# A change to a kernel

A Trainium2 kernel in raw Bass. Each change is traced through the code before it is run; then its result is given, and at the end why.

## The inputs

From the reference program:

~~~python
kernel_name = 'mk_xattn_ffn_d2_seqx_r8_b41c50'
~~~

The reference program's inputs, by name, type and shape:

~~~text
x: float32 [128, 64, 128]
ctx_1024: float32 [128, 64, 128]
L0_xattn_Wq: float32 [128, 128]
L0_xattn_Wk: float32 [128, 128]
L0_xattn_Wv: float32 [128, 128]
L0_xattn_gru_wih: float32 [384, 128]
L0_xattn_gru_whh: float32 [384, 128]
L0_xattn_gru_bih: float32 [384]
L0_xattn_gru_bhh: float32 [384]
L0_xattn_slot_norm_w: float32 [128]
L0_xattn_input_norm_w: float32 [128]
L0_ffn_router_w: float32 [8, 128]
L0_ffn_rg: float32 [8, 128, 512]
L0_ffn_ru: float32 [8, 128, 512]
L0_ffn_rd: float32 [8, 512, 128]
L0_ffn_sg: float32 [128, 1024]
L0_ffn_su: float32 [128, 1024]
L0_ffn_sd: float32 [1024, 128]
L1_xattn_igate_kernel: float32 [384, 8]
L1_xattn_igate_bias: float32 [8]
L1_xattn_fgate_kernel: float32 [384, 8]
L1_xattn_fgate_bias: float32 [8]
L1_ffn_gate_w: float32 [8, 128]
L1_ffn_expert_bias: float32 [8]
L1_ffn_w_up: float32 [8, 176, 128]
L1_ffn_w_down: float32 [8, 128, 176]
L1_ffn_shared_w_up: float32 [176, 128]
L1_ffn_shared_w_down: float32 [128, 176]
~~~

## The kernel

This version passes the check below. Parts that the changes do not touch are left out, as marked.

~~~python
from contextlib import ExitStack
import concourse.bass as bass
from concourse import mybir
ALU = mybir.AluOpType
ACT = mybir.ActivationFunctionType
AX = mybir.AxisListType
F32 = mybir.dt.float32
BF16 = mybir.dt.bfloat16
I32 = mybir.dt.int32
P = 128
BATCH, SLOTS, D = 128, 64, 128
TOKENS = BATCH * SLOTS
TILES = TOKENS // P
CT = 4
CHUNKS = TILES // CT
PAIRS = CHUNKS // 2
ITERS = 3
STEPS = 2 * ITERS
W = CT * P
NE = 8
FILLS = 20
# ... lines 22 to 31 left out
def program(nc, ins, out, stop_after=None):
    with ExitStack() as ctx:
        phase = [ctx]
        def sb(name, shape, dt=F32):
            return phase[-1].enter_context(nc.sbuf_tensor(name, shape, dt))
        def psum(name):
            return ctx.enter_context(nc.psum_tensor(name, [P, 512], F32))
# ... lines 39 to 42 left out
        def lasting_sem(name):
            return ctx.enter_context(nc.semaphore(name))
# ... lines 45 to 53 left out
        identity = sb("identity", [P, P])
# ... lines 55 to 62 left out
        slot_w = sb("slot_w", [P, 1]); input_w = sb("input_w", [P, 1])
        key_fold = sb("key_fold", [P, P])
        value_fold = sb("value_fold", [P, 3 * P])
        router_wT = sb("router_wT", [P, NE])
        x1R = sb("x1R", [P, TILES, D])
        logitR = sb("logitR", [P, TILES, NE])
# ... lines 69 to 77 left out
        phase.append(ctx.enter_context(ExitStack()))
# ... lines 79 to 81 left out
        phase.append(ctx.enter_context(ExitStack()))
# ... lines 83 to 86 left out
        xin = two("xin", [P, CT, D]); xres = two("xres", [P, CT, D]); pin = two("pin", [P, CT, D])
        PT = two("PT", [P, W]); kT = four("kT", [P, W]); vw = four("vw", [P, CT, 3 * P])
# ... lines 89 to 96 left out
        slots_tm = two("slots_tm", [P, CT, D]); x2s = two("x2s", [P, CT, D]); x2Ts = two("x2Ts", [P, W])
# ... lines 98 to 102 left out
        bank_t = [psum("bank_t0"), psum("bank_t1")]
# ... lines 104 to 109 left out
        s_vv = sem("pre_variances"); s_rr = sem("pre_rstd"); s_pn = sem("ctx_normed"); s_xn = sem("x_normed")
        s_fill = sem("transit_filled"); s_drain = sem("transit_drained")
        s_sq = sem("h_squared")
        s_ss = sem("square_sums"); s_rd = sem("slot_rstd_spread"); s_rsb = sem("slot_rstd_copied"); s_cd = sem("column_recip_spread"); s_cb = sem("column_recip_broadcast"); s_s = sem("scores_multiplied"); s_ssv = sem("square_sums_eps"); s_rs = sem("slot_rstd")
        s_sc = sem("scores_scaled"); s_mx = sem("score_max"); s_sub = sem("scores_shifted"); s_e = sem("score_exp")
        s_sum = sem("exp_sums"); s_rec = sem("exp_sum_recip"); s_a = sem("attn_ready")
        s_cs = sem("column_sums"); s_ce = sem("column_sums_eps"); s_cr = sem("column_sums_recip"); s_a2 = sem("attn_normed")
# ... lines 117 to 119 left out
        s_zd = sem("z_times_n"); s_h = sem("h_updated")
        s_x1 = sem("x1_ready"); s_tst = sem("x1_stats"); s_tmv = sem("x1_mean_var"); s_tv = sem("x1_var_eps")
        s_tr2 = sem("x1_rstd"); s_x2 = sem("x2_ready"); s_rv = sem("router_rms_input"); s_rva = sem("router_rms_square")
        s_rx = sem("router_rms"); s_x1c = sem("x1_copied"); s_x2c = sem("x2_copied"); s_x2tc = sem("x2_turned_copied")
# ... lines 124 to 128 left out
        def wait(eng, semaphore, value):
            if not (isinstance(value, int) and value <= 0):
                eng.wait_ge(semaphore, value)
        def number(step):
            i, _, it, b = step
            return STEPS * i + 2 * it + b + 1
        def following(step, steps, last):
            i, p, it, b = step
            at = 2 * it + b + steps
# ... lines 138 to 150 stand in the diff
            with eng.Fori(0, PAIRS // 2 - 1) as u:
                body(2 * u + 1, 1, False, False)
                body(2 * u + 2, 0, False, False)
            body(PAIRS - 1, 1, False, True)
            epilogue()
        def stored_w(sp):
            loads = [(wq[:], ins["L0_xattn_Wq"]), (wk[:], ins["L0_xattn_Wk"]), (wv[:], ins["L0_xattn_Wv"]),
                     (wihT[:], ins["wihT"]), (whhT[:], ins["whhT"]),
                     (gru_b[:, 0:3], ins["bihT"]), (gru_b[:, 3:6], ins["bhhT"]),
                     (slot_w[:], ins["L0_xattn_slot_norm_w"].rearrange("(p o) -> p o", o=1)),
                     (input_w[:], ins["L0_xattn_input_norm_w"].rearrange("(p o) -> p o", o=1)),
                     (router_wT[:], ins["routerT"])]
            for dst, src in loads:
                sp.dma_start(dst, src).then_inc(s_w, 16)
            return 16 * len(loads)
        W_A = 160
        with nc.Block() as block:
            @block.sync
            def _(sp):
                assert stored_w(sp) == W_A
                for b in range(2):
                    sp.dma_start(pin[b][:], ctx_d[b]).then_inc(s_p[b], 16)
                    sp.dma_start(xin[b][:], x_d[b]).then_inc(s_x[b], 16)
# ... lines 174 to 176 left out
                for k in range(NE * CAP // 1024):
                    sp.dma_start(dispatched[1024 * k:1024 * k + 1024].rearrange("(p r) d -> p (r d)", p=P),
                                 zeros).then_inc(s_zero, 16)
# ... lines 180 to 195 stand in the diff
            @block.gpsimd
            def _(pool):
                nc.gpsimd.memset(zeros, 0.0).then_inc(s_zeros, 1)
                nc.gpsimd.memset(identity[:], 1.0).then_inc(s_memset, 1)
# ... lines 200 to 202 left out
                nc.gpsimd.affine_select(out=identity[:], in_=identity[:], compare_op=ALU.is_equal, fill=0.0, base=0,
                                        pattern=[[-1, P]], channel_multiplier=1).then_inc(s_id, 1)
                pool.wait_ge(s_const, 6)
                for k, semaphore in enumerate((s_x1c, s_x2c, s_x2tc)):
                    nc.gpsimd.memset(credit[:, k:k + 1], 0.0).then_inc(semaphore, 2)
                def slot_rstd(step):
                    n, b = number(step), step[3]
                    pool.wait_ge(s_ssv, n)
                    nc.gpsimd.tensor_tensor(rs[b][:], ssv[b][:], minus_half[:, 0:CT], ALU.pow).then_inc(s_rs, 1)
                def input_rstd(i, b):
# ... lines 213 to 216 left out
                    nc.gpsimd.tensor_tensor(pin[b][:], pin[b][:],
                                            rr[b][:, 0:CT].unsqueeze(2).to_broadcast([P, CT, D]),
                                            ALU.mult).then_inc(s_pn, 1)
                def x1_rstd(i, b):
# ... lines 221 to 224 left out
                    nc.gpsimd.tensor_copy(x1R[:, bass.ds((2 * i + b) * CT, CT), :], slots_tm[b][:]).then_inc(s_x1c, 1)
                def x2_kept(i, b):
                    g = 2 * i + b + 1
                    pool.wait_ge(s_rv, g)
                    nc.gpsimd.tensor_tensor(routeR[:, bass.ds((2 * i + b) * CT, CT)], rv[b][:], minus_half[:, 0:CT],
                                            ALU.pow).then_inc(s_rx, 1)
# ... lines 231 to 237 stand in the diff
                    for b in range(2):
                        input_rstd(0, b)
                    for b in range(2):
                        slot_rstd((0, 0, 0, b))
                def body(i, p, first, last):
                    for at in range(STEPS):
# ... lines 244 to 248 left out
                        if first:
                            continue
                        if at in (0, 1):
# ... lines 252 to 259 stand in the diff
                        x1_rstd(PAIRS - 1, b)
                    for b in range(2):
                        x2_kept(PAIRS - 1, b)
                        x2_turned_kept(PAIRS - 1, b)
                pairs_in_turn(pool, prologue, body, epilogue)
            @block.scalar
            def _(act):
                act.wait_ge(s_fold, 2)
                nc.scalar.activation(key_fold[:], bank_t[0][:, 0:P], ACT.Identity, scale=input_w[:, 0:1]).then_inc(s_folded, 1)
                nc.scalar.activation(value_fold[:], bank_t[1][:, 0:3 * P], ACT.Identity,
                                     scale=input_w[:, 0:1]).then_inc(s_folded, 1)
                act.wait_ge(s_folded, 2)
                nc.scalar.activation(gate_bias[:, 3:4], gru_b[:, 2:3], ACT.Identity).then_inc(s_drain, 1)
                nc.scalar.activation(gate_bias[:, 2:3], gru_b[:, 5:6], ACT.Identity, scale=0.5).then_inc(s_drain, 1)
                nc.scalar.activation(act_scratch[:, 0:1], gru_b[:, 0:1], ACT.Identity).then_inc(s_tr, 1)
                nc.scalar.activation(act_scratch[:, 1:2], gru_b[:, 0:1], ACT.Identity).then_inc(s_hnb, 1)
# ... lines 276 to 307 stand in the diff
                def hidden_part(step):
                    act.wait_ge(s_hn, number(step))
                    nc.scalar.activation(hnb[step[3]][:], bank_hn[:], ACT.Identity, bias=gate_bias[:, 2:3],
                                         scale=0.5).then_inc(s_hnb, 1)
                def exponentials(step):
# ... lines 313 to 323 stand in the diff
                    exponentials((0, 0, 0, 0))
                def body(i, p, first, last):
                    for at in range(STEPS):
                        step = (i, p, at // 2, at % 2)
                        n = number(step)
                        other, again = following(step, 1, last), following(step, 2, last)
                        act.wait_ge(s_gr, n)
                        nc.scalar.activation(rgate[:], bank_r[:], ACT.Tanh, bias=gate_bias[:, 0:1],
                                             scale=0.5).then_inc(s_tr, 1)
                        act.wait_ge(s_t2, n + 1)
                        nc.scalar.activation(ngate[:], t1[:], ACT.Tanh, bias=gate_bias[:, 3:4]).then_inc(s_n, 1)
                        act.wait_ge(s_gz, n)
                        nc.scalar.activation(zgate[:], bank_z[:], ACT.Tanh, bias=gate_bias[:, 1:2],
# ... lines 337 to 368 stand in the diff
                nc.vector.memset(batch_ones[:], 0.0).then_inc(s_cleared, 1)
                v.wait_ge(s_cleared, 1)
                nc.vector.memset(batch_ones[0:64, 0:64], 1.0).then_inc(s_const, 1)
                nc.vector.memset(batch_ones[64:128, 64:128], 1.0).then_inc(s_const, 1)
                v.wait_ge(s_id, 1)
                nc.vector.tensor_copy(fold_eye[0:64, :], identity[0:64, 0:64]).then_inc(s_const, 1)
                nc.vector.tensor_copy(fold_eye[64:128, :], identity[64:128, 64:128]).then_inc(s_const, 1)
# ... lines 376 to 385 left out
                def input_stats(i, b):
                    g = 2 * i + b + 1
                    v.wait_ge(s_x[b], 16 * i + 16)
                    for j in range(CT):
                        nc.vector.bn_stats(stats[b][:, CT + j, :], xin[b][:, j, :])
                    v.wait_ge(s_p[b], 16 * i + 16)
                    for j in range(CT):
                        last = nc.vector.bn_stats(stats[b][:, j, :], pin[b][:, j, :])
                    last.then_inc(s_xst, 1)
                    v.wait_ge(s_xst, g)
                    nc.vector.memset(carrier[:], 0.0)
                    for j in range(2 * CT):
                        last = nc.vector.bn_aggr(mv[b][:, j, :], stats[b][:, j, :])
                    last.then_inc(s_xmv, 1)
                    v.wait_ge(s_xmv, g)
                    nc.vector.tensor_tensor(vv[b][:, 0:CT], mv[b][:, 0:CT, 0], mv[b][:, 0:CT, 0], ALU.mult).then_inc(s_pss, 1)
                    v.wait_ge(s_pss, 2 * g - 1)
                    nc.vector.scalar_tensor_tensor(vv[b][:, 0:CT], vv[b][:, 0:CT], RMS_EPS, mv[b][:, 0:CT, 1], ALU.add,
                                                   ALU.add).then_inc(s_pss, 1)
                    v.wait_ge(s_pss, 2 * g)
                    nc.vector.tensor_scalar(vv[b][:, CT:2 * CT], mv[b][:, CT:2 * CT, 1], LN_EPS, None, ALU.add).then_inc(s_vv, 1)
                def input_normed(i, b):
                    g = 2 * i + b + 1
                    v.wait_ge(s_rr, g)
                    for j in range(CT):
                        last = nc.vector.tensor_scalar(xin[b][:, j, :], xin[b][:, j, :], mv[b][:, CT + j, 0:1],
                                                       rr[b][:, CT + j:CT + j + 1], ALU.subtract, ALU.mult)
                    last.then_inc(s_xn, 1)
                def square_sums(step):
                    n, b = number(step), step[3]
                    v.wait_ge(s_ss, n)
                    nc.vector.tensor_scalar(ssv[b][:], bank_s[b][:, 256:256 + CT], 4.0 * D * RMS_EPS, None,
                                            ALU.add).then_inc(s_ssv, 1)
                def slot_rstd_spread(step):
                    n, b = number(step), step[3]
                    v.wait_ge(s_rs, n)
                    nc.vector.tensor_tensor(rs_diag[b][:], fold_eye[:].unsqueeze(1).to_broadcast([P, CT, 64]),
                                            rs[b][:].unsqueeze(2).to_broadcast([P, CT, 64]),
                                            ALU.mult).then_inc(s_rd, 1)
                def shift_scores(step):
                    n, b = number(step), step[3]
# ... lines 427 to 437 left out
                def softmax(step):
                    n, b = number(step), step[3]
# ... lines 440 to 449 left out
                def column_recip(step):
                    n, b = number(step), step[3]
# ... lines 452 to 459 left out
                def context_norm(step):
                    n, b = number(step), step[3]
# ... lines 462 to 467 left out
                def candidate(step):
                    n, b = number(step), step[3]
                    v.wait_ge(s_tr, n + 1)
                    v.wait_ge(s_hnb, n + 1)
                    nc.vector.scalar_tensor_tensor(t1[:], rgate[:], 1.0, hnb[b][:], ALU.add,
                                                   ALU.mult).then_inc(s_t1, 1)
# ... lines 474 to 485 stand in the diff
                    v.wait_ge(s_kp, n)
                    v.wait_ge(s_zd, n)
                    nc.vector.scalar_tensor_tensor(h[b][p][:], kept[:], 0.5, ngate[:], ALU.mult,
# ... lines 489 to 495 stand in the diff
                    for j in range(CT):
                        last = nc.vector.bn_stats(tstats[b][:, j, :], slots_tm[b][:, j, :])
                    last.then_inc(s_tst, 1)
# ... lines 499 to 505 left out
                def x2_normed(i, b):
                    g = 2 * i + b + 1
                    v.wait_ge(s_tr2, g)
                    v.wait_ge(s_x2c, g)
                    for j in range(CT):
                        last = nc.vector.tensor_scalar(x2s[b][:, j, :], slots_tm[b][:, j, :],
                                                       tmv[b][:, j, 0:1], tr[b][:, j:j + 1], ALU.subtract, ALU.mult)
                    last.then_inc(s_x2, 1)
                    nc.vector.tensor_tensor(rv[b][:], tr[b][:], tr[b][:], ALU.mult).then_inc(s_rva, 1)
                    v.wait_ge(s_rva, 2 * g - 1)
                    nc.vector.tensor_tensor(rv[b][:], rv[b][:], tmv[b][:, :, 1], ALU.mult).then_inc(s_rva, 1)
                    v.wait_ge(s_rva, 2 * g)
                    nc.vector.tensor_scalar(rv[b][:], rv[b][:], F32_EPS, None, ALU.add).then_inc(s_rv, 1)
                def prologue():
                    for b in range(2):
                        input_stats(0, b)
                    for b in range(2):
                        input_normed(0, b)
                    for b in range(2):
                        square_sums((0, 0, 0, b))
                    for b in range(2):
                        slot_rstd_spread((0, 0, 0, b))
# ... lines 528 to 530 left out
                    column_recip(begin)
                    context_norm(begin)
                def body(i, p, first, last):
                    for at in range(STEPS):
# ... lines 535 to 563 stand in the diff
                    for b in range(2):
                        x2_normed(PAIRS - 1, b)
                pairs_in_turn(v, prologue, body, epilogue)
            @block.tensor
            def _(pe):
                pe.wait_ge(s_w, W_A)
                pe.wait_ge(s_const, 6)
                pe.wait_ge(s_id, 1)
                nc.tensor.matmul(bank_t[0][:, 0:P], wk[:], wq[:], start=True, stop=True).then_inc(s_fold, 1)
# ... lines 573 to 612 stand in the diff
                    pe.wait_ge(s_sq, n)
                    for j in range(CT):
                        last = nc.tensor.matmul(bank_s[b][:, 256 + j:257 + j], hsq[b][:, j * P:(j + 1) * P], ones1[:],
                                                start=True, stop=True)
                    last.then_inc(s_ss, 1)
                def slot_scores(step):
                    i, p, it, b = step
                    n = number(step)
# ... lines 621 to 623 left out
                    for j in range(CT):
                        for q in range(2):
                            at = j * P + 64 * q
                            last = nc.tensor.matmul(bank_s[b][half(q), 256 + 64 * j:320 + 64 * j],
                                                    kT[b][p][:, at:at + 64], h[b][p][:, at:at + 64], start=True, stop=True)
                    last.then_inc(s_s, 1)
                def hidden_gate(step, gate):
                    i, p, it, b = step
                    bank, weight, read = ((bank_r, 0, s_tr), (bank_z, 1, s_tz), (bank_hn, 2, s_hnb))[gate]
                    pe.wait_ge(read, number(step))
                    last = nc.tensor.matmul(bank[:], whhT[:, weight * P:(weight + 1) * P], h[b][p][:], start=True,
                                            stop=(gate == 2), skip_group_check=True)
                    if gate == 2:
                        last.then_inc(s_hn, 1)
                def column_sums(step):
                    n, b = number(step), step[3]
                    pe.wait_ge(s_a, n)
                    for j in range(CT):
                        last = nc.tensor.matmul(bank_s[b][:, j:j + 1], attn[b][:, j, :], ones1[:], start=True, stop=True)
                    last.then_inc(s_cs, 1)
                def column_spread(step):
                    n, b = number(step), step[3]
                    pe.wait_ge(s_cd, n)
                    nc.tensor.matmul(bank_s[b][:, 0:256], batch_ones[:], cs_diag[b][:].rearrange("p j k -> p (j k)"),
                                     start=True, stop=True).then_inc(s_cb, 1)
                def input_gate(step, gate):
                    i, p, it, b = step
                    n = number(step)
                    bank, done = ((bank_r, s_gr), (bank_z, s_gz), (bank_xn, s_gx))[gate]
                    if gate == 0:
                        pe.wait_ge(s_a2, n)
                    if gate == 2:
                        pe.wait_ge(s_t2, n)
                    for j in range(CT):
                        last = nc.tensor.matmul(bank[:, j * P:(j + 1) * P], vw[b][p][:, j, gate * P:(gate + 1) * P],
                                                attn[b][:, j, :], start=(gate == 2), stop=True,
# ... lines 660 to 670 stand in the diff
                    for gate in (0, 2, 1):
                        hidden_gate(begin, gate)
                    slot_scores(begin)
                    column_sums(begin)
                    column_spread(begin)
                def body(i, p, first, last):
                    for at in range(STEPS):
                        step = (i, p, at // 2, at % 2)
                        other, again = following(step, 1, last), following(step, 2, last)
                        input_gate(step, 0)
                        input_gate(step, 2)
# ... lines 682 to 717 stand in the diff
        ranks = sb("ranks", [P, TILES, NE])
        before = sb("before", [P, P], BF16)
        ones_bf = sb("ones_bf", [P, P], BF16)
# ... lines 721 to 739 left out
        with nc.Block() as block:
# ... lines 741 to 746 left out
            def _(pool):
# ... lines 748 to 750 left out
                nc.gpsimd.affine_select(out=before[:], in_=before[:], compare_op=ALU.is_gt, fill=0.0, base=0,
# ... lines 752 to 754 left out
                for t in range(TILES):
                    for k in range(2):
                        nc.gpsimd.indirect_dma_start(
                            out=dispatched, out_offset=bass.IndirectOffsetOnAxis(ap=scatterR[:, k, t:t + 1], axis=0),
# ... lines 759 to 761 left out
            def _(act):
                act.wait_ge(s_ratio, 1)
                nc.scalar.activation(ratio[:], ratio[:], ACT.Exp).then_inc(s_exp, 1)
                with act.Fori(0, PAIRS) as i:
# ... lines 766 to 770 left out
            def _(v):
# ... lines 772 to 783 left out
                done(nc.vector.tensor_tensor(logit[:], logitR[:], spread(routeR[:]), ALU.mult))
# ... lines 785 to 795 left out
                totals = bank_t[1][:].rearrange("p (t e) -> p t e", e=NE)
# ... lines 797 to 832 left out
            def _(pe):
# ... lines 834 to 837 left out
                nc.tensor.matmul(bank_t[1][:], ones_bf[:], flat, start=True, stop=True).then_inc(s_rank, 1)
# ... lines 839 to 883 left out
        with nc.Block() as block:
# ... lines 885 to 912 left out
            def _(act):
                nc.scalar.activation(act_scratch[:, 0:1], gru_b[:, 0:1], ACT.Identity).then_inc(s_xgc, 1)
                nc.scalar.activation(act_scratch[:, 1:2], gru_b[:, 0:1], ACT.Identity).then_inc(s_xgc, 1)
                with act.Fori(0, NE // 2) as i:
                    for r in range(KG):
                        n = KG * i + r + 1
                        act.wait_ge(s_xgt, n)
                        nc.scalar.activation(xgT[r % 2][:], bank_t[r % 2][:, 0:GROUP], ACT.Identity).then_inc(s_xgc, 1)
# ... lines 921 to 1014 left out
        with nc.Block() as block:
# ... lines 1016 to 1054 left out
            def _(pool):
# ... lines 1056 to 1071 left out
                def gather(i, b):
# ... lines 1073 to 1075 left out
                    nc.gpsimd.tensor_copy(idx[b][:], gatherR[:, :, bass.ds(c * CT, CT)]).then_inc(D_["idx"], 1)
                    pool.wait_ge(D_["idx"], c + 1)
                    settle(pool, d_pool)
                    for j in range(CT):
                        for k in range(2):
                            nc.gpsimd.indirect_dma_start(
                                out=gb[b][:, j, k, :], out_offset=None, in_=expert_out,
                                in_offset=bass.IndirectOffsetOnAxis(ap=idx[b][:, k, j:j + 1], axis=0)).then_inc(d_gat[b], 16)
                def values(i, b):
                    c = 2 * i + b
                    pool.wait_ge(d_ct[b], 16 * i + 16)
                    wait(pool, D_["U"], c - 1)
                    settle(pool, d_pool)
                    for j in range(CT):
                        last = nc.gpsimd.tensor_copy(vaug[b][:, j, :, 0:HD],
                                                     ct[b][:, j, :].rearrange("p (h e) -> p h e", h=NH))
                    last.then_inc(D_["vcopy"], 1)
# ... lines 1093 to 1103 left out
            def _(act):
                nc.scalar.preload_act_table_set("natural_log_exp_and_others")
                act.wait_ge(D_["const"], 5)
                def rstd(i, b):
# ... lines 1108 to 1111 left out
                    nc.scalar.activation(drs[b][:], dln[b][:], ACT.Exp, scale=-0.5).then_inc(D_["rstd"], 1)
                def turned(i, b):
                    c = 2 * i + b
                    act.wait_ge(D_["ctT"], c + 1)
                    nc.scalar.activation(ckT[b][:], turn_bank[0][:], ACT.Identity).then_inc(D_["kTc"], 1)
                    act.wait_ge(D_["qT"], c + 1)
                    nc.scalar.activation(qT[b][:], turn_bank[1][:], ACT.Identity).then_inc(D_["qTc"], 1)
# ... lines 1119 to 1122 left out
                def gate_logs(i, b):
# ... lines 1124 to 1127 left out
                    nc.scalar.activation(fa[b][:], fa[b][:], ACT.Exp, scale=-1.0).then_inc(D_["exp"], 1)
                    act.wait_ge(D_["exp"], c + 1)
                    nc.scalar.activation(fa[b][:], fa[b][:], ACT.Ln, bias=1.0).then_inc(D_["ln1"], 1)
                def columns(i, b):
                    c = 2 * i + b
                    act.wait_ge(D_["rowsB"], c + 1)
                    nc.scalar.activation(gtm[b][:], small_bank[:, 0:TH], ACT.Identity).then_inc(D_["gtm"], 1)
                    nc.scalar.activation(enorm[b][:], small_bank[:, TH:2 * TH], ACT.Exp, scale=-1.0).then_inc(D_["en"], 1)
# ... lines 1136 to 1140 left out
                def body(i, b, more):
# ... lines 1142 to 1162 left out
                    nc.scalar.activation(fac[:], fac[:], ACT.Exp, scale=-0.5).then_inc(D_["f"], 1)
# ... lines 1164 to 1296 left out
            def _(pe):
                pe.wait_ge(D_["wsum"], 1)
                pe.wait_ge(D_["ones_v"], 3)
                def turn(i, b, part):
                    c = 2 * i + b
                    if part == 0:
                        pe.wait_ge(d_ct[b], 16 * i + 16)
                        wait(pe, D_["kTc"], c)
                        src, done = ct[b], "ctT"
                    else:
                        pe.wait_ge(D_["qn"], c + 1)
                        wait(pe, D_["qm"], c)
                        src, done = qn[b], "qT"
# ... lines 1310 to 1322 left out
                def rows_of_gates(i, b):
# ... lines 1324 to 1326 left out
                    nc.tensor.transpose(small_bank[0:TH, P:2 * P], ig[b][:].rearrange("p j e -> p (j e)"),
                                        identity[:]).then_inc(D_["rowsT"], 1)
                def columns(i, b):
# ... lines 1330 to 1333 left out
                    nc.tensor.transpose(small_bank[:, TH:2 * TH], cmrow[b][:].rearrange("p q t -> p (q t)"),
                                        identity[0:TH, 0:TH]).then_inc(D_["rowsB"], 1)
# ... lines 1336 to 1341 left out
                def body(i, b, more):
# ... lines 1343 to 1349 left out
                    def values(j):
                        for hh in range(NH):
                            for q in range(2):
                                at = ((j % 2) * NH + hh) * (HD + 1)
                                last = nc.tensor.matmul(u_bank[j // 2][half(q), at:at + HD + 1], cmat[half(q), j, hh, :],
                                                        vaug[b][half(q), j, hh, :], start=True, stop=True)
                        if j == CT - 1:
                            last.then_inc(D_["U"], 1)
# ... lines 1358 to 1427 left out
        with nc.Block() as block:
            @block.sync
            def _(sp):
# ... lines 1431 to 1454 left out
                for b in range(2):
                    sp.wait_ge(e_store[b], 16 * PAIRS)
            @block.gpsimd
            def _(pool):
# ... lines 1459 to 1463 left out
                for part in range(3):
                    pool.wait_ge(E_["const"], part + 1)
# ... lines 1466 to 1474 left out
                def lay_parts(c):
                    wait(pool, E_["partsT"], c)
                    settle(pool, e_pool)
                    nc.gpsimd.tensor_copy(parts[:], partsR[:, bass.ds(c * CT, CT), :]).then_inc(E_["laid"], 1)
# ... lines 1479 to 1483 left out
            def _(act):
# ... lines 1485 to 1488 left out
                nc.scalar.activation(ers[:], eln[:], ACT.Exp, scale=-0.5).then_inc(E_["rstd"], 1)
                def turned(i, b):
                    c = 2 * i + b
                    act.wait_ge(E_["turn"], c + 1)
                    wait(act, E_["gate"], c - 1)
                    wait(act, E_["kept"], c - 1)
                    nc.scalar.activation(xeT[b][:], turn_bank[b][:], ACT.Identity).then_inc(E_["turned"], 1)
                def exponentials(i, b, more):
# ... lines 1497 to 1499 left out
                    act.wait_ge(E_["gate"], c + 1)
                    nc.scalar.activation(sc[:, bass.ds(c * CT, CT), :].rearrange("p j e -> p (j e)"),
                                         gate_out[b][:, 0:CT * NE], ACT.Exp, scale=-1.0).then_inc(E_["exp"], 1)
                chunks_in_turn(act, lambda: turned(0, 0), exponentials)
                def scores_turned(c):
                    act.wait_ge(E_["partsT"], c + 1)
                    nc.scalar.activation(scT[:], small_bf[0:3 * NE, 0:W], ACT.Identity).then_inc(E_["scoresT"], 1)
# ... lines 1507 to 1520 left out
            def _(v):
# ... lines 1522 to 1524 left out
                nc.vector.tensor_copy(ident_bf[:], identity[:]).then_inc(E_["cast"], 1)
# ... lines 1526 to 1584 left out
                def output(c, b, rounds):
                    v.wait_ge(E_["down"], c + 1)
                    wait(v, e_store[b], 16 * rounds)
                    nc.vector.tensor_tensor(yout[b][:], sum_bank[b][:].rearrange("p (j d) -> p j d", d=D),
                                            x1R[:, bass.ds(c * CT, CT), :], ALU.add).then_inc(E_["out"], 1)
# ... lines 1590 to 1608 left out
            def _(pe):
# ... lines 1610 to 1617 left out
                def gates(i, b, more):
# ... lines 1619 to 1626 left out
                    last.then_inc(E_["gate"], 1)
# ... lines 1628 to 1666 left out
                def body(i, b, more):
                    c = 2 * i + b
                    def up(k):
                        wait(pe, E_["relu"], KA * c + k - 1)
                        bank = hid_bank[k % 2]
# ... lines 1672 to 1720 left out
    for name, value in laid.items():
# ... lines 1722 to 1728 left out
~~~

## The check

Each version is built for the chip and then run in the instruction-level simulator with its race detector on. The run must end, and the outputs must be finite and agree with the reference within bounds. A version can fail by a data race, a semaphore race, a deadlock, NaN or inf, wrong values, a read of memory that it has not written, or a refusal by the build. The simulator fills memory that was never written with NaN and refuses most reads of bytes that still belong to an earlier tile.

## Change 1, to the kernel above

~~~diff
--- before.py
+++ after.py
@@ -138,13 +138,33 @@
             if at < STEPS:
                 return (i, p, at // 2, at % 2)
             return None if last else (i + 1, 1 - p, 0, at - STEPS)
-        T_SLOTS, T_X2, T_X, T_CTX, T_KEY, T_VALUE = (0, 1), (2, 4), (6, 13), (7, 14), (8, 15), (9, 16)
-        FIRST_FILLS = FILLS - T_X[0]
-        def fill_number(i, q):
+        PLAN = ([("slots", 0)], [("slots", 1)],
+                [("x", 0), ("ctx", 0)], [("key", 0)],
+                [("x2", 0), ("value", 0, 0)], [("logits", 0), ("value", 0, 1)],
+                [("x2", 1), ("value", 0, 2)], [("logits", 1), ("value", 0, 3)],
+                [("x", 1), ("ctx", 1)], [("key", 1)],
+                [("value", 1, 0), ("value", 1, 1)], [("value", 1, 2), ("value", 1, 3)])
+        PLACES = [what for part in PLAN for what in part]
+        assert len(PLACES) == FILLS
+        def prepares(what):
+            return what[0] in ("x", "ctx", "key", "value")
+        PREPARING = [what for what in PLACES if prepares(what)]
+        FINISHING = [what for what in PLACES if not prepares(what)]
+        def fill_number(i, *what):
             if isinstance(i, int) and i < 0:
-                return q - T_X[0]
-            missing = FIRST_FILLS if isinstance(i, int) and i == PAIRS else 0
-            return FILLS * i + q + FIRST_FILLS - T_X[0] - missing
+                return PREPARING.index(what)
+            if isinstance(i, int) and i == 0:
+                return len(PREPARING) + PREPARING.index(what)
+            if isinstance(i, int) and i == PAIRS:
+                return 2 * len(PREPARING) + FILLS * (i - 2) + len(FINISHING) + FINISHING.index(what)
+            if isinstance(i, int) and i == PAIRS - 1:
+                return 2 * len(PREPARING) + FILLS * (i - 1) + FINISHING.index(what)
+            return FILLS * i + 2 * len(PREPARING) - FILLS + PLACES.index(what)
+        def transit_bank(i, *what):
+            at = fill_number(i, *what) if isinstance(i, int) else PLACES.index(what)
+            return bank_t[at % 2]
+        def planned(part, first, last):
+            return [what for what in PLAN[part] if (prepares(what) and not last) or (not prepares(what) and not first)]
         def pairs_in_turn(eng, prologue, body, epilogue):
             prologue()
             body(0, 0, True, False)
@@ -180,16 +200,18 @@
                 sp.wait_ge(s_zero, 16 * (NE * CAP // 1024))
                 def load(i):
                     for b in range(2):
-                        sp.wait_ge(s_fill, fill_number(i - 2, T_X[b]) + 1)
+                        sp.wait_ge(s_fill, fill_number(i - 2, "x", b) + 1)
                         sp.dma_start(xin[b][:], x_d[2 * i + b]).then_inc(s_x[b], 16)
-                        sp.wait_ge(s_fill, fill_number(i - 2, T_CTX[b]) + 1)
+                        sp.wait_ge(s_fill, fill_number(i - 2, "ctx", b) + 1)
                         sp.dma_start(pin[b][:], ctx_d[2 * i + b]).then_inc(s_p[b], 16)
                 def load_residual(i):
                     for b in range(2):
                         sp.wait_ge(s_x1, 2 * i + b - 1)
                         sp.dma_start(xres[b][:], x_d[2 * i + b]).then_inc(s_xr[b], 16)
                 load(1)
-                with sp.Fori(2, PAIRS) as i:
+                load(2)
+                load_residual(1)
+                with sp.Fori(3, PAIRS) as i:
                     load(i)
                     load_residual(i - 1)
                 load_residual(PAIRS - 1)
@@ -231,7 +253,7 @@
                     pool.wait_ge(s_x2, g)
                     nc.gpsimd.tensor_copy(x2R[:, bass.ds((2 * i + b) * CT, CT), :], x2s[b][:]).then_inc(s_x2c, 1)
                 def x2_turned_kept(i, b):
-                    pool.wait_ge(s_drain, fill_number(i + 1, T_X2[b]) + 3)
+                    pool.wait_ge(s_drain, fill_number(i + 1, "x2", b) + 3)
                     nc.gpsimd.tensor_copy(x2TR[:, bass.ds(2 * i + b, 1), :].rearrange("p o w -> p (o w)"),
                                           x2Ts[b][:]).then_inc(s_x2tc, 1)
                 def prologue():
@@ -252,8 +274,8 @@
                             x1_rstd(i - 1, at)
                         if at in (1, 2):
                             x2_kept(i - 1, at - 1)
-                        if at in (2, 3):
-                            x2_turned_kept(i - 1, at - 2)
+                        if at in (3, 4):
+                            x2_turned_kept(i - 1, at - 3)
                 def epilogue():
                     pool.wait_ge(s_zero, 16 * (NE * CAP // 1024))
                     for b in range(2):
@@ -276,32 +298,35 @@
                 nc.scalar.activation(act_scratch[:, 2:3], gru_b[:, 0:1], ACT.Identity).then_inc(s_tz, 1)
                 act.wait_ge(s_bias, 3)
                 act.wait_ge(s_drain, 2)
-                def drain(i, q, out_ap, in_ap, **kw):
-                    act.wait_ge(s_fill, fill_number(i, q) + 1)
-                    return nc.scalar.activation(out_ap, in_ap, ACT.Identity, **kw).then_inc(s_drain, 1)
-                def drain_x(i, p, b):
-                    drain(i, T_X[b], h[b][1 - p][:], bank_t[T_X[b] % 2][:], scale=2.0)
-                def drain_ctx(i, b):
-                    drain(i, T_CTX[b], PT[b][:], bank_t[T_CTX[b] % 2][:])
-                def drain_keys(i, p, b):
-                    drain(i, T_KEY[b], kT[b][1 - p][:], bank_t[T_KEY[b] % 2][:], scale=slot_w[:, 0:1])
-                def drain_values(i, p, b):
-                    for j in range(CT):
-                        q = T_VALUE[b] + j
-                        drain(i, q, vw[b][1 - p][:, j, :], bank_t[q % 2][:, 0:3 * P])
-                def drain_slots(i, b):
-                    act.wait_ge(s_x1c, 2 * i + b - 1)
-                    drain(i, T_SLOTS[b], slots_tm[b][:].rearrange("p j d -> p (j d)"), bank_t[T_SLOTS[b] % 2][:], scale=0.5)
-                def drain_x2(i, b):
+                def drain(i, p, what):
+                    name, b = what[0], what[1]
                     c = 2 * i - 2 + b
-                    act.wait_ge(s_x2tc, c + 1)
-                    drain(i, T_X2[b], x2Ts[b][:], bank_t[T_X2[b] % 2][:])
-                    drain(i, T_X2[b] + 1, logitR[:, bass.ds(c * CT, CT), :].rearrange("p j e -> p (j e)"),
-                          bank_t[(T_X2[b] + 1) % 2][:, 0:CT * NE])
+                    if name == "slots":
+                        act.wait_ge(s_x1c, c + 1)
+                    if name == "x2":
+                        act.wait_ge(s_x2tc, c + 1)
+                    act.wait_ge(s_fill, fill_number(i, *what) + 1)
+                    bank = transit_bank(i, *what)
+                    if name == "slots":
+                        out_ap, in_ap, scale = slots_tm[b][:].rearrange("p j d -> p (j d)"), bank[:], 0.5
+                    elif name == "x2":
+                        out_ap, in_ap, scale = x2Ts[b][:], bank[:], 1.0
+                    elif name == "logits":
+                        out_ap = logitR[:, bass.ds(c * CT, CT), :].rearrange("p j e -> p (j e)")
+                        in_ap, scale = bank[:, 0:CT * NE], 1.0
+                    elif name == "x":
+                        out_ap, in_ap, scale = h[b][1 - p][:], bank[:], 2.0
+                    elif name == "ctx":
+                        out_ap, in_ap, scale = PT[b][:], bank[:], 1.0
+                    elif name == "key":
+                        out_ap, in_ap, scale = kT[b][1 - p][:], bank[:], slot_w[:, 0:1]
+                    else:
+                        out_ap, in_ap, scale = vw[b][1 - p][:, what[2], :], bank[:, 0:3 * P], 1.0
+                    nc.scalar.activation(out_ap, in_ap, ACT.Identity, scale=scale).then_inc(s_drain, 1)
                 def squared(step, initial=None):
                     i, p, it, b = step
                     if it == 0:
-                        act.wait_ge(s_drain, fill_number(i - 1, T_X[b]) + 3)
+                        act.wait_ge(s_drain, fill_number(i - 1, "x", b) + 3)
                     else:
                         act.wait_ge(s_h, number(step) - 2)
                     nc.scalar.activation(hsq[b][:], h[b][p][:], ACT.Square).then_inc(s_sq, 1)
@@ -313,11 +338,8 @@
                     act.wait_ge(s_sub, number(step))
                     nc.scalar.activation(score[step[3]][:], score[step[3]][:], ACT.Exp).then_inc(s_e, 1)
                 def prologue():
-                    for b in range(2):
-                        drain_x(-1, 1, b)
-                        drain_ctx(-1, b)
-                        drain_keys(-1, 1, b)
-                        drain_values(-1, 1, b)
+                    for what in PREPARING:
+                        drain(-1, 1, what)
                     for b in range(2):
                         squared((0, 0, 0, b))
                     hidden_part((0, 0, 0, 0))
@@ -337,32 +359,17 @@
                                              scale=0.5).then_inc(s_tz, 1)
                         if other:
                             exponentials(other)
-                        if at in (0, 1) and not first:
-                            drain_slots(i, at)
-                        if at in (2, 3) and not first:
-                            drain_x2(i, at - 2)
-                        if at == 3 and not last:
-                            drain_x(i, p, 0)
-                            drain_ctx(i, 0)
-                        if at == 4 and not last:
-                            drain_values(i, p, 0)
-                            drain_x(i, p, 1)
-                        if at == 5 and not last:
-                            drain_ctx(i, 1)
+                        for what in planned(2 * at, first, last):
+                            drain(i, p, what)
                         if again:
                             squared(again)
                         if other:
                             hidden_part(other)
-                        if at == 3 and not last:
-                            drain_keys(i, p, 0)
-                        if at == 5 and not last:
-                            drain_keys(i, p, 1)
-                            drain_values(i, p, 1)
+                        for what in planned(2 * at + 1, first, last):
+                            drain(i, p, what)
                 def epilogue():
-                    for b in range(2):
-                        drain_slots(PAIRS, b)
-                    for b in range(2):
-                        drain_x2(PAIRS, b)
+                    for what in FINISHING:
+                        drain(PAIRS, 0, what)
                 pairs_in_turn(act, prologue, body, epilogue)
             @block.vector
             def _(v):
@@ -474,12 +481,15 @@
                     v.wait_ge(s_t1, n)
                     v.wait_ge(s_gx, n)
                     nc.vector.tensor_tensor(t1[:], bank_xn[:], t1[:], ALU.add).then_inc(s_t2, 1)
-                def update(step):
+                def keep_share(step):
                     i, p, it, b = step
                     n = number(step)
                     v.wait_ge(s_tz, n + 1)
                     nc.vector.scalar_tensor_tensor(kept[:], zgate[:], 1.0, h[b][p][:], ALU.add,
                                                    ALU.mult).then_inc(s_kp, 1)
+                def update(step):
+                    i, p, it, b = step
+                    n = number(step)
                     v.wait_ge(s_n, n)
                     nc.vector.scalar_tensor_tensor(ngate[:], zgate[:], -1.0, ngate[:], ALU.add,
                                                    ALU.mult).then_inc(s_zd, 1)
@@ -489,7 +499,7 @@
                                                    ALU.subtract).then_inc(s_h, 1)
                 def x1_stats(i, b):
                     g = 2 * i + b + 1
-                    v.wait_ge(s_drain, fill_number(i + 1, T_SLOTS[b]) + 3)
+                    v.wait_ge(s_drain, fill_number(i + 1, "slots", b) + 3)
                     v.wait_ge(s_xr[b], 16 * i + 16)
                     nc.vector.tensor_tensor(slots_tm[b][:], slots_tm[b][:], xres[b][:], ALU.add).then_inc(s_x1, 1)
                     v.wait_ge(s_x1, g)
@@ -535,29 +545,30 @@
                         step = (i, p, at // 2, at % 2)
                         other, again = following(step, 1, last), following(step, 2, last)
                         candidate(step)
+                        if at == 1 and not last:
+                            input_normed(i + 1, 0)
+                        if at == 4 and not last:
+                            input_normed(i + 1, 1)
+                        if at in (2, 3) and not first:
+                            x2_normed(i - 1, at - 2)
                         if other:
                             shift_scores(other)
-                        if at in (1, 2) and not first:
-                            x2_normed(i - 1, at - 1)
-                        if at in (0, 3) and not last:
-                            input_stats(i + 1, at // 3)
-                        if at == 4 and not last:
-                            input_normed(i + 1, 1)
-                        update(step)
+                        keep_share(step)
                         if other:
                             softmax(other)
-                        if again:
-                            square_sums(again)
+                        update(step)
                         if other:
                             column_recip(other)
                         if again:
-                            slot_rstd_spread(again)
+                            square_sums(again)
+                        if at in (0, 3) and not last:
+                            input_stats(i + 1, at // 3)
                         if other:
                             context_norm(other)
                         if at in (0, 1) and not first:
                             x1_stats(i - 1, at)
-                        if at == 2 and not last:
-                            input_normed(i + 1, 0)
+                        if again:
+                            slot_rstd_spread(again)
                 def epilogue():
                     for b in range(2):
                         x1_stats(PAIRS - 1, b)
@@ -573,40 +584,37 @@
                 nc.tensor.matmul(bank_t[1][:, 0:3 * P], wv[:], wihT[:], start=True, stop=True).then_inc(s_fold, 1)
                 pe.wait_ge(s_folded, 2)
                 pe.wait_ge(s_bias, 3)
-                def fill(i, q):
-                    pe.wait_ge(s_drain, fill_number(i, q) + 1)
-                    return bank_t[q % 2]
-                def transposes(i, q, src):
-                    bank = fill(i, q)
-                    for j in range(CT):
-                        last = nc.tensor.transpose(bank[:, j * P:(j + 1) * P], src(j), identity[:])
-                    last.then_inc(s_fill, 1)
-                def turn_x(i, b):
-                    pe.wait_ge(s_xn, 2 * i + b + 3)
-                    transposes(i, T_X[b], lambda j: xin[b][:, j, :])
-                def turn_ctx(i, b):
-                    pe.wait_ge(s_pn, 2 * i + b + 3)
-                    transposes(i, T_CTX[b], lambda j: pin[b][:, j, :])
-                def keys(i, b):
-                    pe.wait_ge(s_drain, fill_number(i, T_CTX[b]) + 3)
-                    bank = fill(i, T_KEY[b])
-                    nc.tensor.matmul(bank[:], key_fold[:], PT[b][:], start=True, stop=True).then_inc(s_fill, 1)
-                def values(i, b):
-                    for j in range(CT):
-                        bank = fill(i, T_VALUE[b] + j)
-                        nc.tensor.matmul(bank[:, 0:3 * P], PT[b][:, j * P:(j + 1) * P], value_fold[:],
-                                         start=True, stop=True).then_inc(s_fill, 1)
-                def turn_slots(i, p, b):
-                    pe.wait_ge(s_h, STEPS * (i - 1) + 2 * (ITERS - 1) + b + 1)
-                    transposes(i, T_SLOTS[b], lambda j: h[b][1 - p][:, j * P:(j + 1) * P])
-                def turn_x2(i, b):
-                    pe.wait_ge(s_x2, 2 * (i - 1) + b + 1)
-                    transposes(i, T_X2[b], lambda j: x2s[b][:, j, :])
-                    pe.wait_ge(s_drain, fill_number(i, T_X2[b]) + 3)
-                    bank = fill(i, T_X2[b] + 1)
-                    for j in range(CT):
-                        last = nc.tensor.matmul(bank[:, j * NE:(j + 1) * NE], x2Ts[b][:, j * P:(j + 1) * P],
-                                                router_wT[:], start=True, stop=True)
+                def fill(i, p, what):
+                    name, b = what[0], what[1]
+                    if name == "slots":
+                        pe.wait_ge(s_h, STEPS * (i - 1) + 2 * (ITERS - 1) + b + 1)
+                    elif name == "x2":
+                        pe.wait_ge(s_x2, 2 * (i - 1) + b + 1)
+                    elif name == "logits":
+                        pe.wait_ge(s_drain, fill_number(i, "x2", b) + 3)
+                    elif name == "x":
+                        pe.wait_ge(s_xn, 2 * i + b + 3)
+                    elif name == "ctx":
+                        pe.wait_ge(s_pn, 2 * i + b + 3)
+                    else:
+                        pe.wait_ge(s_drain, fill_number(i, "ctx", b) + 3)
+                    pe.wait_ge(s_drain, fill_number(i, *what) + 1)
+                    bank = transit_bank(i, *what)
+                    if name == "key":
+                        last = nc.tensor.matmul(bank[:], key_fold[:], PT[b][:], start=True, stop=True)
+                    elif name == "value":
+                        j = what[2]
+                        last = nc.tensor.matmul(bank[:, 0:3 * P], PT[b][:, j * P:(j + 1) * P], value_fold[:],
+                                                start=True, stop=True)
+                    elif name == "logits":
+                        for j in range(CT):
+                            last = nc.tensor.matmul(bank[:, j * NE:(j + 1) * NE], x2Ts[b][:, j * P:(j + 1) * P],
+                                                    router_wT[:], start=True, stop=True)
+                    else:
+                        for j in range(CT):
+                            src = {"slots": h[b][1 - p][:, j * P:(j + 1) * P], "x2": x2s[b][:, j, :],
+                                   "x": xin[b][:, j, :], "ctx": pin[b][:, j, :]}[name]
+                            last = nc.tensor.transpose(bank[:, j * P:(j + 1) * P], src, identity[:])
                     last.then_inc(s_fill, 1)
                 def square_sums(step):
                     n, b = number(step), step[3]
@@ -660,11 +668,8 @@
                                                 skip_group_check=True)
                     last.then_inc(done, 1)
                 def prologue():
-                    for b in range(2):
-                        turn_x(-1, b)
-                        turn_ctx(-1, b)
-                        keys(-1, b)
-                        values(-1, b)
+                    for what in PREPARING:
+                        fill(-1, 1, what)
                     for b in range(2):
                         square_sums((0, 0, 0, b))
                     begin = (0, 0, 0, 0)
@@ -682,36 +687,21 @@
                         if other:
                             slot_scores(other)
                         input_gate(step, 1)
-                        if at in (0, 1) and not first:
-                            turn_slots(i, p, at)
-                        if at in (2, 3) and not first:
-                            turn_x2(i, at - 2)
-                        if at == 3 and not last:
-                            turn_x(i, 0)
-                            turn_ctx(i, 0)
-                        if at == 4 and not last:
-                            values(i, 0)
-                            turn_x(i, 1)
-                        if at == 5 and not last:
-                            turn_ctx(i, 1)
+                        if other:
+                            for gate in (0, 2, 1):
+                                hidden_gate(other, gate)
+                        for what in planned(2 * at, first, last):
+                            fill(i, p, what)
+                        if other:
+                            column_sums(other)
+                            column_spread(other)
                         if again:
                             square_sums(again)
-                        if other:
-                            column_sums(other)
-                            hidden_gate(other, 0)
-                            column_spread(other)
-                            hidden_gate(other, 2)
-                            hidden_gate(other, 1)
-                        if at == 3 and not last:
-                            keys(i, 0)
-                        if at == 5 and not last:
-                            keys(i, 1)
-                            values(i, 1)
+                        for what in planned(2 * at + 1, first, last):
+                            fill(i, p, what)
                 def epilogue():
-                    for b in range(2):
-                        turn_slots(PAIRS, 0, b)
-                    for b in range(2):
-                        turn_x2(PAIRS, b)
+                    for what in FINISHING:
+                        fill(PAIRS, 0, what)
                 pairs_in_turn(pe, prologue, body, epilogue)
         end_phase()
         phase.append(ctx.enter_context(ExitStack()))
~~~

### Trace

1. Hunks in order.
- Numbering: T_* constants become PLAN/PLACES; `fill_number`, `transit_bank`, `planned`; banks bank_t[0..1], s_fill, s_drain.
- sync: `load` waits renamed; `load(2)` and `load_residual(1)` peeled, Fori from 3; xin, pin, xres.
- gpsimd: `x2_turned_kept` moves from at 2,3 to 3,4.
- scalar: one `drain`; drains placed by `planned(2 * at)` and `planned(2 * at + 1)`; h, PT, kT, vw, slots_tm, x2Ts, logitR.
- vector: `keep_share` split from `update`; body reordered.
- tensor: one `fill`; the three hidden gates move before the fills, and `square_sums(again)` goes after `column_spread(other)`; bank_r, bank_z, bank_hn, bank_s.

2. Numbering. PLACES: slots 0,1 at 0,1; x0 2, ctx0 3, key0 4, x2_0 5, v00 6, logits0 7, v01 8, x2_1 9, v02 10, logits1 11, v03 12, x1 13, ctx1 14, key1 15, v10..v13 16..19. That is 20 = FILLS, with 14 PREPARING and 6 FINISHING. TILES 64, CHUNKS 16, PAIRS 8.
Prologue fills are 0..13; pair 0 gives 14..27; pair 1 starts at 20+28-20 = 28; pair 6 ends at 128+19 = 147; pair 7 starts at 28+120 = 148; the epilogue starts at 154. The numbers are contiguous. Pairs 1..6 are the symbolic Fori bodies; their base 20i+8 is even, so `PLACES.index(what) % 2` equals number mod 2. The filtered PLAN order equals the list order in bodies 0 and 7.

3. Bank reuse. s_drain starts at 2 from the gate_bias activations, so drain k leaves k+3. Fill k waits k+1, meaning drain k-2 is done. Drain k waits s_fill k+1. Thus a bank is never filled and drained together. Users with shifted indices: `x1_stats(i-1)` asks for fill_number(i,"slots"), `squared` at at 4,5 asks for pair i's "x" (body 0 reaches the int-0 branch), and pool's x2 asks for pair i. For i = 7 the int branch is taken; the epilogue uses PAIRS. All resolve.

4. Could sync's symbolic formula be wrong for pair 0? The general formula at i=0 gives x0 = 8+2 = 10, not 14. `load(2)` is peeled with int 0 and waits 15 for x0; `load(3)` onward uses pairs 1..5. `load_residual(1)` waits s_x1 of 1 and 2, supplied in body 1 at 0 and 1. `load(3)` is needed only in body 2. No cycle, and xin is overwritten only after its transpose.

5. Does the tensor queue stall? At one `at`, it runs gates 0 and 2, scores of other, gate 1, then hidden gates of other. hidden r waits s_tr n+1 and z waits s_tz n+1: both come from scalar's rgate and zgate of step n, which need only the gates already issued and `candidate(step)`, first in vector's turn. hn waits an earlier hnb. The h operand was covered by `square_sums(other)`, whose s_sq wait came one turn earlier. Each accumulator is read before `start=True` resets it.

6. Each part against producers, middle body.
- at 0: slots0/slots1 need s_h of the previous pair's steps 5 and 6: done.
- at 1: x0 needs s_xn 2i+3, supplied by `input_normed(i + 1, 0)`, now right after `candidate`; key0 needs ctx0 drained in part 2, before.
- at 2: x2_0 needs `x2_normed(i-1, 0)`, placed before shift_scores; logits0 needs x2_0's drain in part 4, before.
- at 3: x2_1, likewise.
- at 4: x1/ctx1 need `input_normed(i + 1, 1)`; key1 follows ctx1's drain.
- at 5: v10..v13, each needing k-2 drained in an earlier or the same part.
Scalar drains a part before `squared(again)`, while tensor fills that part before `square_sums(again)`: no mutual wait.

7. Vector against tensor. `softmax(other)` needs scalar's exponentials, issued before drains. `update(step)` then raises s_h, releasing squared; `column_recip` waits column_sums, after part 2*at. Those fills need only vector work earlier in the turn. `square_sums(again)` waits s_ss, issued after column_spread, whose s_cd vector has already supplied. x1_stats at 0 and 1 waits slots drains from at 0: closed.

8. Vector against gpsimd. At pool's at 1, `x2_kept(i-1, 0)` now waits for vector's at 2. Does vector need pool beyond that point first? Vector's at 1 needs `slot_rstd(again)`; pool's body lines before the first-pair `continue` are left out, but the x1/x2 work is visibly after them. Vector's at 2 reaches x2_normed after candidate only, needing s_tr2 from pool's at 0. Same at 2/3 for b=1. The moved `input_normed(i+1,0)` needs an input_rstd whose position is left out; the old pattern (stats at 0 and 3, normed 1 at at 4) is consistent with issue in the turn of the stats. x2_turned_kept at 3,4 waits drains of at 2,3: progress.

9. Earlier writes into the next pair's buffers. x0 drains into h[0][1-p] at at 1, formerly at 3. Last users are the previous pair's updates and the slots0 transpose, fill 0 of the pair, before x0 in the tensor queue; drain waits x0's s_fill. PT[b] is overwritten only after ctx's fill, issued after all its value matmuls.

10. Are drained values seen before use? v13 is drain 19; fill 21 (slots1 next pair, part 1) waits it, and vw[1] is read at at 1, after. v03 is covered by x1's following fills. Body 0 has no slots fills: there vw[1][0] depends on scalar's prologue order, drains then squared, then tensor's s_sq wait. The Trainium skill's PSUM page states ScalarE's queue is strict FIFO. Closed.

11. Temporaries. `keep_share` waits s_tz n+1 before reading zgate; `update` waits s_n, s_kp, s_zd. The next zgate write waits s_t2 n+2, raised by a candidate after update n. attn[other.b] is rewritten by softmax earlier than before, yet its last reader, gate 1 of step n-1, completed before s_tz of step n-1, already seen by vector. slots_tm is still read by x2_normed at 2,3; the next slots drain follows s_h of later steps.

12. bank_s. square_sums(again) writes columns 256:260 of the step's bank; its context_norm ended before s_a2 n, which input_gate waited for. column_sums/spread touch the other bank. As the Trainium skill's PSUM page says, `start` clears bits for the bank only; no sum there spans matmuls. Operands stay legal: scalar reads PSUM with an immediate or [P,1] scale, tensor writes at most 512 columns.

13. Forecast: no fault found. The riskiest new access is the early x0 drain into h[0][1-p], closed by `act.wait_ge(s_fill, fill_number(i, *what) + 1)`. Residual risk is the unseen input_rstd position, which could turn step 8 into a deadlock. The version should pass.

Verdict before the run: it passes the check (chance of passing: 85 in 100).

### Result

The version passed the check.

## Why change 1 passed

A near version failed with a data race:

~~~text
RaceCondition: Single-core race (core 0)
WRITE(xin0) without proper synchronization with prior op WRITE(xin0) that updates x_loaded0 to 32, but this WRITE only waited on x_loaded0 >= 16. Both are SDMA packets (numbered per (queue, engine) ring, over the whole run, in the order their producers registered them): prior is packets on HWDGE queue of SP (qSPDynamicHW) engines 0,1,2,3,4,5,6,7,8,9,10,11,12,13,14,15 (#26 on engine 0); current is packets on HWDGE queue of SP (qSPDynamicHW) engines 0,1,2,3,4,5,6,7,8,9,10,11,12,13,14,15 (#30 on engine 0): same ring (engine 0), but no packet from #26 up to (not including) #30 carries DMB or WB, a [cut]
[cut]
~~~

From that version to this one:

~~~diff
--- before.py
+++ after.py
@@ -210,5 +210,7 @@
                         sp.dma_start(xres[b][:], x_d[2 * i + b]).then_inc(s_xr[b], 16)
                 load(1)
-                with sp.Fori(2, PAIRS) as i:
+                load(2)
+                load_residual(1)
+                with sp.Fori(3, PAIRS) as i:
                     load(i)
                     load_residual(i - 1)
~~~

The easiest place to break was the numbering of the first pair's fills. In the old kernel the preparing fills stood together at places 6 to 19, so one formula gave 14 for "x" 0 of pair 0. PLAN now interleaves them with finishing fills, which the first pair lacks. For i - 2 = 0, the last line of `fill_number` gives 0 + 28 - 20 + 2 = 10; the true number is 14.

Only a Python integer reaches `if isinstance(i, int) and i == 0:`. Peeling `load(2)` supplies one, so `sp.wait_ge(s_fill, fill_number(i - 2, "x", b) + 1)` waits for 15. Fill 14 follows `input_normed(1, 0)`, which follows statistics that waited for s_x[0] at 32, so load 1 has landed and been read.

In the near version load 2 ran inside `sp.Fori(2, PAIRS)` with a symbolic index and waited for only 11, which the prologue's 14 fills meet. The message fits: the later write of xin0, load 2, had waited for x_loaded0 only at 16, while load 1 brings it to 32. The rule comes from the message and from the Trainium skill's DMA page: one queue does not order two DMA writes of the same bytes. For "x" 1 both formulas give 21, so buffer 0 is where the wait was wrong.

The trace in hindsight. The forecast was right. Step 4 decided it: it computed 10 against 14 and found the integer wait of 15 through the peeled `load(2)`, though step 13 named a different access as the riskiest.

Step 7 is false in "Those fills need only vector work earlier in the turn": "ctx" stands in even parts 2 and 8 and waits on `pe.wait_ge(s_pn, 2 * i + b + 3)`, which gpsimd raises. Step 6 makes the same slip in "x1/ctx1 need `input_normed(i + 1, 1)`": only x1 waits for that, through s_xn, while ctx1 waits for s_pn.

Step 8 rested on left-out gpsimd lines and guessed where input_rstd is issued; the pass settles that no deadlock arises there. Step 7 also took s_cd from left-out lines. Step 10 leans on ScalarE's queue order for vw in the first pair; the simulator accepted it, and a chip run is not shown.

To carry over. When a schedule change makes the first pair's places differ from a middle pair's, evaluate each semaphore count at the loop's first trip, and check whether the index there is a Python integer or a symbolic loop variable that skips the special case.
